# A change to a kernel

A Trainium2 kernel in Tile for eight cores. Each change is traced through the code before it is run; then its result is given, and at the end why.

## The inputs

From the reference program:

~~~python
kernel_name = 'mk_hybrid_d1_jaxref_r4_00306e'
~~~

The reference program's inputs, by name, type and shape, before any split over the cores:

~~~text
L0_attn_a_x: bfloat16 [1, 4096, 256]
L0_attn_a_Wq: bfloat16 [256, 256]
L0_attn_a_Wk: bfloat16 [256, 256]
L0_attn_a_Wv: bfloat16 [256, 256]
L0_attn_a_Wo: bfloat16 [256, 256]
L0_attn_a_bo: bfloat16 [256]
L0_attn_a_denom_bias: bfloat16 [1, 16, 1, 1]
L0_attn_b_q_proj_weight: bfloat16 [256, 256]
L0_attn_b_k_proj_weight: bfloat16 [256, 256]
L0_attn_b_v_proj_weight: bfloat16 [256, 256]
L0_attn_b_o_proj_weight: bfloat16 [256, 256]
L0_ffn_phi_w: bfloat16 [2048, 256]
L0_ffn_phi_b: bfloat16 [2048]
L0_ffn_expert_w: bfloat16 [64, 256, 256]
L0_ffn_expert_b: bfloat16 [64, 256]
~~~

## The kernel

This version passes the check below.

~~~python
from contextlib import ExitStack
import concourse.bass as bass
from concourse import mybir
BF = mybir.dt.bfloat16
F32 = mybir.dt.float32
ACTF = mybir.ActivationFunctionType
ALU = mybir.AluOpType
AX = mybir.AxisListType
ET = mybir.EngineType
G8 = [list(range(8))]
FULL = 0.97
def input_shard_spec():
    m = ("core_a", "core_b", "hbm")
    return {
        "L0_attn_a_denom_bias": (None, m, None, None),
        "L0_ffn_expert_w": (m, None, None),
        "L0_ffn_expert_b": (m, None),
    }
def kernel(tc, ins, outs):
    nc = tc.nc
    V, S, G, PE, SP = nc.vector, nc.scalar, nc.gpsimd, nc.tensor, nc.sync
    out = outs[0]
    PSUM = bass.MemoryType.PSUM
    st = ExitStack()
    const = st.enter_context(tc.tile_pool(name="const", bufs=1))
    work = st.enter_context(tc.tile_pool(name="work", bufs=2))
    psO = st.enter_context(tc.tile_pool(name="psO", bufs=1, space=PSUM))
    pools = {}
    def banks(name, bufs, side=False):
        if "pool" in pools:
            pools.pop("stack").close()
        pools["stack"] = ExitStack()
        pools["side"] = side
        pools["pool"] = pools["stack"].enter_context(tc.tile_pool(name=name, bufs=bufs, space=PSUM))
    turns = [0]
    def mt(shape, dtype, name):
        turns[0] ^= 1
        if turns[0] and pools.get("side"):
            return pools["pool"].tile(shape, dtype, name=name, tag="side")
        return psO.tile(shape, dtype, name=name, tag="misc")
    def bank(shape, dtype=F32):
        return pools["pool"].tile(shape, dtype, name="bank")
    def warm(n, after=None):
        ps = psO.tile([128, 512], F32, name="ops")
        if after is not None:
            PE.matmul(ps[:, 0:128], lhsT=after, rhs=after, start=True, stop=True, skip_group_check=True)
        for _ in range(n):
            PE.matmul(ps[:], lhsT=nomask[:, 0:128], rhs=nomask[:], start=True, stop=True, skip_group_check=True)
    def exchange(dst, src, repeat=None, rearrange=None):
        with tc.collective(replica_groups=G8, shared_outs=[dst], sems=1) as cc:
            (recv,) = cc.sems
            inc = cc.remote_dma_broadcast_einops(
                dst, src, remote_sem=recv, repeat=repeat, rearrange=rearrange
            )
            cc.wait_inc(recv, inc, acquire=[dst])
    pid = SP.partition_id()
    x_sb = [const.tile([128, 256], F32, name="x_sb%d" % t) for t in range(4)]
    x_ld = [const.tile([128, 256], BF, name="x_ld%d" % t) for t in range(4)]
    xv = ins["L0_attn_a_x"][0].rearrange("(t r p) d -> t r p d", r=8, p=128)
    for t in range(4):
        SP.dma_start(out=x_ld[t][:], in_=xv[t, bass.ds(pid, 1)].rearrange("o p d -> (o p) d"))
    wn = {}
    wns = const.tile([128, 8, 2, 256], BF, name="wns", tag="wn")
    for key, nm, eng in (
        ("qA", "L0_attn_a_Wq", S), ("kA", "L0_attn_a_Wk", S), ("vA", "L0_attn_a_Wv", S),
        ("oA", "L0_attn_a_Wo", SP),
        ("qB", "L0_attn_b_q_proj_weight", None), ("kB", "L0_attn_b_k_proj_weight", None),
        ("vB", "L0_attn_b_v_proj_weight", None), ("oB", "L0_attn_b_o_proj_weight", None),
    ):
        t_ = wns[:, len(wn)]
        wn[key] = t_
        if eng is not None:
            eng.dma_start(out=t_, in_=ins[nm][:, :].rearrange("(o p) i -> p o i", p=128))
    phn = const.tile([128, 16, 256], BF, name="phn", tag="XTX")
    phb = const.tile([128, 2048], BF, name="phb")
    G.memset(phb[:], 0.0)
    ew = const.tile([128, 8, 2, 256], BF, name="ew")
    eb = const.tile([128, 2, 256], BF, name="eb")
    def late_loads():
        S.dma_start(out=phn[:], in_=ins["L0_ffn_phi_w"][:, :].rearrange("(o p) i -> p o i", p=128))
        S.dma_start(out=phb[0:1, :], in_=ins["L0_ffn_phi_b"][:].partition_broadcast(1))
        yield 2
        for key, nm in (("qB", "L0_attn_b_q_proj_weight"), ("kB", "L0_attn_b_k_proj_weight"),
                        ("vB", "L0_attn_b_v_proj_weight"), ("oB", "L0_attn_b_o_proj_weight")):
            SP.dma_start(out=wn[key], in_=ins[nm][:, :].rearrange("(o p) i -> p o i", p=128))
        SP.dma_start(out=ew[:], in_=ins["L0_ffn_expert_w"][:, :, :].rearrange("n (k p) h -> p n k h", p=128))
        for n in range(8):
            SP.dma_start(out=eb[32 * (n % 4):32 * (n % 4) + 32, n // 4, :],
                         in_=ins["L0_ffn_expert_b"][n].partition_broadcast(32))
        for t in range(4):
            yield 1
            add_bias(t)
    def add_bias(t):
        G.tensor_tensor(out=x_sb[t][:], in0=x_ld[t][:], in1=bo[:], op=ALU.add)
    bo = const.tile([128, 256], BF, name="bo")
    SP.dma_start(out=bo[:], in_=ins["L0_attn_a_bo"][:].partition_broadcast(128))
    db_ld = const.tile([128, 2], BF, name="db_ld")
    SP.dma_start(out=db_ld[:], in_=ins["L0_attn_a_denom_bias"][0, :, 0, 0].partition_broadcast(128))
    edb = const.tile([128, 2], F32, name="edb")
    def diag_fill(ap, pattern, base):
        G.affine_select(out=ap, in_=ap, pattern=pattern, compare_op=ALU.not_equal, fill=1.0,
                        base=base, channel_multiplier=1)
    ident = const.tile([128, 128], BF, name="ident")
    V.memset(ident[:], 0.0)
    diag_fill(ident[:], [[-1, 128]], 0)
    ones = const.tile([128, 128], BF, name="ones")
    V.memset(ones[:], 1.0)
    mhalf = const.tile([128, 4], F32, name="mhalf")
    V.memset(mhalf[:], -0.5)
    tri = const.tile([128, 4, 128], BF, name="tri")
    V.memset(tri[:], 0.0)
    G.affine_select(out=tri[:], in_=tri[:], pattern=[[0, 4], [1, 128]], compare_op=ALU.is_ge, fill=-1e30,
                    base=0, channel_multiplier=-1)
    nomask = const.tile([128, 512], BF, name="nomask")
    V.memset(nomask[:], 0.0)
    QA = [const.tile([128, 8, 128], BF, name="QA%d" % t) for t in range(2)] * 2
    KA = [const.tile([128, 8, 128], BF, name="KA%d" % t) for t in range(2)] * 2
    VA = [const.tile([128, 8, 2, 32], BF, name="VA%d" % t) for t in range(4)]
    U32 = mybir.dt.uint32
    for t in range(4):
        if t < 2:
            V.memset(QA[t][:].bitcast(U32), 0)
            V.memset(KA[t][:].bitcast(U32), 0)
            for u in range(4):
                V.memset(KA[t][:, :, 32 * u + 16:32 * u + 18], 1.0)
        V.memset(VA[t][:].bitcast(U32), 0)
        G.memset(VA[t][:, :, :, 16:17], 1.0)
    fold = const.tile([128, 64], BF, name="fold")
    G.memset(fold[:], 0.0)
    diag_fill(fold[:], [[-1, 64]], 0)
    diag_fill(fold[:], [[-1, 64]], -64)
    QT = [const.tile([128, 8, 128], BF, name="QT%d" % t) for t in range(4)]
    KT = [const.tile([128, 8, 128], BF, name="KT%d" % t) for t in range(4)]
    S.activation(out=edb[:], in_=db_ld[:], func=ACTF.Exp)
    WT = {a: const.tile([128, 2, 8, 3, 32], BF, name="WT" + a) for a in "AB"}
    WoT = {a: const.tile([32, 8, 256], BF, name="WoT" + a) for a in "AB"}
    phT = const.tile([128, 2, 2048], BF, name="phT")
    def prep_qkv(a):
        for qi, q in enumerate("qkv"):
            w = wn[q + a]
            ps = bank([128, 2, 256], BF) if a == "A" else mt([128, 2, 256], BF, name="wps")
            for i in range(2):
                for o in range(2):
                    PE.transpose(ps[:, i, o * 128:(o + 1) * 128], w[:, o, i * 128:(i + 1) * 128], ident[:])
            src = ps[:].rearrange("p i (s c) -> p i s c", c=32)
            if a == "A":
                S.copy(out=WT[a][:, :, :, qi, :], in_=src)
            else:
                V.tensor_copy(out=WT[a][:, :, :, qi, :], in_=src)
            yield 1
    def prep_o(a):
        w = wn["o" + a]
        for rr in range(2):
            ps = mt([32, 4, 256], BF, name="wps2")
            for r in range(4):
                for o in range(2):
                    PE.transpose(ps[:, r, o * 128:(o + 1) * 128],
                                 w[:, o, (rr * 4 + r) * 32:(rr * 4 + r) * 32 + 32], ident[:])
            V.tensor_copy(out=WoT[a][:, rr * 4:rr * 4 + 4, :], in_=ps[:])
            yield 1
    def prep_phi():
        for i in range(2):
            for h in range(2):
                ps = mt([128, 1024], BF, name="wps3")
                for o in range(8):
                    PE.transpose(ps[:, o * 128:(o + 1) * 128], phn[:, h * 8 + o, i * 128:(i + 1) * 128], ident[:])
                V.tensor_copy(out=phT[:, i, h * 1024:(h + 1) * 1024], in_=ps[:])
                yield 1
    def ln_stats(xin):
        stats = work.tile([128, 6], F32, name="stats")
        mv = work.tile([128, 2], F32, name="mv")
        rstd = work.tile([128, 1], F32, name="rstd")
        V.bn_stats(out=stats[:], in_=xin)
        V.bn_aggr(out=mv[:], in_=stats[:])
        V.tensor_scalar(out=rstd[:], in0=mv[:, 1:2], scalar1=1e-5, scalar2=None, op0=ALU.add)
        G.tensor_tensor(out=rstd[:], in0=rstd[:], in1=mhalf[:, 0:1], op=ALU.pow)
        return mv, rstd
    def ln_norm(t, xin, st_):
        mv, rstd = st_
        xn = work.tile([128, 256], BF, name="xn%d" % t, bufs=1)
        V.tensor_scalar(out=xn[:], in0=xin, scalar1=mv[:, 0:1], scalar2=rstd[:],
                        op0=ALU.subtract, op1=ALU.mult)
        return xn
    def ln_turn(t, xn, ps, eng=None):
        for i in range(2):
            PE.transpose(ps[:, i], xn[:, i * 128:(i + 1) * 128], ident[:])
        xT = work.tile([128, 2, 128], BF, name="xT%d" % t, bufs=1)
        if eng is S:
            S.copy(out=xT[:], in_=ps[:])
        else:
            V.tensor_copy(out=xT[:], in_=ps[:])
        return xT
    RXt = [const.tile([128, 8, 96], BF, name="RX%d" % t) for t in range(2)]
    RX23 = const.tile([128, 8, 2, 96], BF, name="RX23")
    RX = [RXt[0][:], RXt[1][:], RX23[:, :, 0], RX23[:, :, 1]]
    def front_sum(a, t):
        if a == "A":
            return None
        ps = bank([128, 256])
        combine_mm(t, ps[:])
        return ps
    def front_stats(a, t, ps):
        xin = x_ld[t][:]
        if a == "B":
            V.tensor_tensor(out=x_sb[t][:], in0=x_sb[t][:], in1=ps[:], op=ALU.add)
            xin = x_sb[t][:]
        return xin, ln_stats(xin)
    def front_norm(a, t, ps):
        return ln_norm(t, *front_stats(a, t, ps))
    def qkv(a, xT, hf, ps, TXt, eng):
        for i in range(2):
            PE.matmul(ps[:], lhsT=xT[:, i], rhs=WT[a][:, i, 4 * hf:4 * hf + 4].rearrange("p s q c -> p (s q c)"),
                      start=(i == 0), stop=(i == 1))
        dst = TXt[:, 4 * hf:4 * hf + 4, :]
        if eng is S:
            S.copy(out=dst, in_=ps[:].rearrange("p (s c) -> p s c", c=96))
        else:
            V.tensor_copy(out=dst, in_=ps[:].rearrange("p (s c) -> p s c", c=96))
    def front_qkv(a, t, xn, TXt):
        xT = ln_turn(t, xn, bank([128, 2, 128], BF), S)
        if a == "A":
            warm(2)
        for hf in range(2):
            qkv(a, xT, hf, bank([128, 384]), TXt, S)
    def front_rest(a, xs, TX):
        for i in range(2):
            xT = ln_turn(2 + i, xs[i], mt([128, 2, 128], BF, name="xtp"))
            yield 1
            for hf in range(2):
                qkv(a, xT, hf, mt([128, 384], F32, name="qkvps"), TX[:, :, i], V)
                yield 1
        exchange(RX23[:].rearrange("p r t f -> p r (t f)"), TX[:].rearrange("p r t f -> p r (t f)"),
                 rearrange="R p S f -> S p R f")
        yield 4
    def turn(src, dst, t, eng=None):
        ps = bank([128, 8, 128], BF) if t == 0 else mt([128, 8, 128], BF, name="btp")
        for u in range(8):
            PE.transpose(ps[:, u], src[t][:, u], ident[:])
        if eng is S:
            S.copy(out=dst[t][:], in_=ps[:])
        else:
            V.tensor_copy(out=dst[t][:], in_=ps[:])
    def row_max(t, QAv):
        neg = work.tile([128, 128], F32, name="neg", tag="xt", bufs=1)
        V.memset(neg[:], 0.0)
        G.affine_select(out=neg[:], in_=neg[:], pattern=[[-1, 128]], compare_op=ALU.is_ge, fill=-1e30,
                        base=0, channel_multiplier=1)
        for T in range(8):
            for h in range(2):
                rows = slice(32 * h, 32 * h + 16)
                nk = 8 * t + T + 1
                mxs = work.tile([128, 9], F32, name="mxs")
                n = 0
                for k0 in range(0, nk, 4):
                    w = min(4, nk - k0)
                    ps = mt([128, 512], F32, name="rmp")
                    PE.matmul(ps[:, 0:w * 128], lhsT=QT[t][rows, T],
                              rhs=KT[k0 // 8][rows, k0 % 8:k0 % 8 + w].rearrange("p t c -> p (t c)"),
                              start=True, stop=True)
                    if k0 + w == nk:
                        d = slice((w - 1) * 128, w * 128)
                        V.tensor_tensor(out=ps[:, d], in0=ps[:, d], in1=neg[:], op=ALU.add)
                    V.tensor_reduce(out=mxs[:, n:n + 1], in_=ps[:, 0:w * 128], axis=AX.X, op=ALU.max)
                    n += 1
                m = work.tile([128, 1], F32, name="mrow")
                hi = work.tile([128, 2], BF, name="mhi")
                V.tensor_reduce(out=m[:], in_=mxs[:, 0:n], axis=AX.X, op=ALU.max)
                V.tensor_scalar(out=hi[:, 0:1], in0=m[:], scalar1=-1.0, scalar2=None, op0=ALU.mult)
                V.scalar_tensor_tensor(out=hi[:, 1:2], in0=m[:], scalar=-1.0, in1=hi[:, 0:1],
                                       op0=ALU.mult, op1=ALU.subtract)
                for u in range(2):
                    V.tensor_copy(out=QAv[:, T, u, h, 16:18], in_=hi[:])
    def build(a, t):
        QAv = QA[t][:].rearrange("p T (u h c) -> p T u h c", u=2, h=2)
        KAv = KA[t][:].rearrange("p T (u h c) -> p T u h c", u=2, h=2)
        Rq = RX[t][:, :, 0:32].rearrange("p T (h c) -> p T h c", c=16)
        Rk = RX[t][:, :, 32:64].rearrange("p T (h c) -> p T h c", c=16)
        Rv = RX[t][:, :, 64:96].rearrange("p T (h c) -> p T h c", c=16)
        while pending(("build", t - 1)) or t > 1 and pending("front"):
            yield 1
        for u in range(2):
            (V if t == 0 else G).tensor_copy(out=KAv[:, :, u, :, 0:16], in_=Rk)
        for u in range(2):
            if t == 0:
                S.copy(out=QAv[:, :, u, :, 0:16], in_=Rq)
            else:
                G.tensor_copy(out=QAv[:, :, u, :, 0:16], in_=Rq)
        G.tensor_copy(out=VA[t][:, :, :, 0:16], in_=Rv)
        if a == "B" and not slow:
            own = work.tile([128, 8, 2, 16], F32, name="own", tag="thb", bufs=1)
            V.tensor_tensor(out=own[:], in0=Rq, in1=Rk, op=ALU.mult)
            owns = work.tile([128, 8, 2], F32, name="owns", bufs=1)
            V.tensor_reduce(out=owns[:], in_=own[:], axis=AX.X, op=ALU.add)
            for u in range(2):
                V.tensor_scalar(out=QAv[:, :, u, :, 16], in0=owns[:], scalar1=-1.0, scalar2=-240.0,
                                op0=ALU.mult, op1=ALU.add)
        yield 2
        turn(KA, KT, t)
        yield 1
        turn(QA, QT, t, S if t == 0 else None)
        if slow:
            row_max(t, QAv)
            turn(QA, QT, t)
        yield 1
    OS = {}
    CHK = const.tile([128, 960], F32, name="CHK")
    DEN = CHK[:, 0:128].rearrange("p (a j k) -> p a j k", a=2, j=8)
    TOT = CHK[:, 128:192].rearrange("p (j k) -> p j k", j=8)
    SD = CHK[:, 192:704].rearrange("p (a t n) -> p a t n", a=2, t=4)
    SC = CHK[:, 704:960].rearrange("p (a t n) -> p a t n", a=2, t=4)
    slow = False
    queue, other = [], []
    named = {}
    deferred = []
    def flush(due=1 << 30):
        while deferred and deferred[0][0] <= due:
            deferred.pop(0)[1]()
    clock = [0]
    def push(gen, name=None, front=False, to=None):
        ent = [gen, clock[0]]
        to = queue if to is None else to
        if front:
            to.insert(0, ent)
        else:
            to.append(ent)
        if name is not None:
            named[name] = ent
    def drain(name):
        ent = named.pop(name, None)
        for q in (queue, other):
            if ent in q:
                flush()
                for _ in ent[0]:
                    flush()
                q.remove(ent)
    def pending(name):
        return named.get(name) in queue or named.get(name) in other
    balance = [0]
    cols = [0]
    class Counted:
        def matmul(self, out, lhsT, rhs, **kw):
            cols[0] += rhs.free_size() * rhs.partition_size() // 128
            return nc.tensor.matmul(out, lhsT=lhsT, rhs=rhs, **kw)
        def transpose(self, out, in_, idn):
            cols[0] += in_.free_size()
            return nc.tensor.transpose(out, in_, idn)
    PE = Counted()
    def tick(n):
        clock[0] += 1
        tick_steps(n)
    def tick_steps(n):
        before = cols[0]
        flush(clock[0])
        step(queue, True)
        step(other, False)
    def step(q, one):
        before = cols[0]
        for ent in list(q):
            if ent in q and ent[1] <= clock[0]:
                try:
                    ent[1] = clock[0] + (next(ent[0]) or 1)
                except StopIteration:
                    if ent in q:
                        q.remove(ent)
                if one and cols[0] > before:
                    break
    def attention(a):
        ai = "AB".index(a)
        caps = (3, 2) if a == "A" else (3, 3)
        flat = []
        for j in range(8):
            flat.append(("D1", j, 0, None))
            flat.append(("D2", j, 1, None))
            units = [(u % 2, u // 2) for u in range(8 * j)]
            first = 2 if a == "A" else 3
            m = -(-(8 * j + 3 - first) // sum(caps)) if j else 0
            sizes = list(caps) * m
            sizes[0:1] = [first] * len(sizes[0:1])
            if a == "B":
                sizes = [3] * (8 * j // 3) + [8 * j % 3] * (8 * j % 3 > 0)
            spare = sum(sizes) - 8 * j
            for p in range(len(sizes) - 1, 0, -1):
                if spare and sizes[p] == 3:
                    sizes[p] -= 1
                    spare -= 1
            assert sum(sizes) == 8 * j
            b = 0
            for n in sizes:
                grp = sorted(units[b:b + n])
                b += n
                flat.append(("off", j, int(b == n and a == "A"), grp))
            if a == "A" and not sizes:
                flat.append(("off", j, 1, []))
            if sizes or a == "A":
                flat[-1] = ("last",) + flat[-1][1:]
        bufs, b = [], 0
        for gr in flat:
            if gr[0] == "D1" and a == "A":
                b = 0
            bufs.append(b)
            b ^= 1
        def q_ap(g, j, lo, hi=4):
            r0 = 4 * (j % 2)
            return QT[j // 2][32 * g:32 * g + 32, r0 + lo:r0 + hi].rearrange("p t c -> p (t c)")
        def k_ap(g, kt):
            return KT[kt // 8][32 * g:32 * g + 32, kt % 8]
        def pieces(kind):
            if kind == "D1":
                return ([(h, d, 512 * h + 128 * d, 128, d, d + 1) for d in range(4) for h in range(2)]
                        + [(0, 1, 1024, 256, 2, 4)])
            return ([(h, d, 512 * h + off, w, lo, 4) for d, off, w, lo in ((0, 0, 384, 1), (2, 384, 128, 3))
                     for h in range(2)] + [(1, 1, 1024, 256, 2, 4)] * (a == "B"))
        def columns(gr):
            kind, j, gi, units = gr
            if kind in ("D1", "D2"):
                return 1280 if kind == "D1" or a == "B" else 1024
            return 1024 + 256 if gi else 512 * len(units)
        def do_qk(gr, i):
            kind, j, gi, units = gr
            b = bufs[i]
            ps = pools["pool"].tile([128, 512 * caps[b]], F32, name="sps%d" % b)
            if kind in ("off", "last"):
                for i, (h, kt) in enumerate(units):
                    g = (2 * kt + h) % 4
                    PE.matmul(ps[:, i * 512:(i + 1) * 512], lhsT=k_ap(g, kt), rhs=q_ap(g, j, 0),
                              start=True, stop=True, skip_group_check=True)
                if gi:
                    PE.matmul(ps[:, 1024:1280], lhsT=k_ap(3, 4 * j + 1), rhs=q_ap(3, j, 2), start=True, stop=True,
                              skip_group_check=True)
                return ps
            for h, d, off, w, lo, hi in pieces(kind):
                g = h + 2 * (w == 256)
                PE.matmul(ps[:, off:off + w], lhsT=k_ap(g, 4 * j + d), rhs=q_ap(g, j, lo, hi),
                          start=(off == 1024 or d == 0), stop=(kind == "D2" or w == 256), skip_group_check=True)
            if kind == "D1":
                for hh in range(2):
                    PE.matmul(ps[:, 512 * hh:512 * hh + 512], lhsT=ident[:],
                              rhs=tri[:].rearrange("p d c -> p (d c)"), start=False, stop=True, skip_group_check=True)
            return ps
        def vmax(o, i0, i1):
            V.tensor_tensor(out=o, in0=i0, in1=i1, op=ALU.max)
        def do_exp(gr, ps):
            kind, j, gi, units = gr
            n = columns(gr)
            pt = work.tile([128, 1536], BF, name="pt", bufs=5)
            lo = 0 if units is None or units else 1024
            S.activation(out=pt[:, lo:n], in_=ps[:, lo:n], func=ACTF.Exp, scale=0.25)
            return pt
        M, held = {}, {}
        def do_max(gr, pt):
            kind, j, gi, units = gr
            if kind == "D1":
                held["acc"] = work.tile([128, 2048], BF, name="acc")
                held["D1"] = pt
                held["live"] = set()
                M[j] = held["acc"][:, 512:1536].rearrange("p (h q) -> p h q", h=2)
                return
            m, acc, live = M[j], held["acc"], held["live"]
            if kind == "D2":
                d1 = held.pop("D1")
                t1 = d1[:, 0:1024].rearrange("p (h q) -> p h q", h=2)
                d2 = pt[:, 0:1024].rearrange("p (h q) -> p h q", h=2)
                vmax(m[:, :, 128:512], t1[:, :, 128:512], d2[:, :, 0:384])
                V.tensor_copy(out=m[:, :, 0:128], in_=t1[:, :, 0:128])
                vmax(m[:, 0, 256:512], m[:, 0, 256:512], d1[:, 1024:1280])
                vmax(m[:, :, 384:512], m[:, :, 384:512], d2[:, :, 384:512])
                return
            if gi:
                vmax(m[:, 1, 256:512], m[:, 1, 256:512], pt[:, 1024:1280])
            hs = [h for h, _ in units]
            if not hs:
                return
            lo = 512 if hs[0:2] == [0, 1] else 0
            n = 512 * len(hs)
            x = {0: 0, 1: 1536}.get(hs[1] if len(hs) == 3 else None)
            if x is not None and x not in live:
                live.add(x)
                vmax(acc[:, 512:1536], acc[:, 512:1536], pt[:, 512 - lo:1536 - lo])
                V.tensor_copy(out=acc[:, x:x + 512], in_=pt[:, x - lo:x - lo + 512])
            else:
                vmax(acc[:, lo:lo + n], acc[:, lo:lo + n], pt[:, 0:n])
            if kind == "last":
                for x in sorted(live):
                    h = x // 1536
                    vmax(m[:, h], m[:, h], acc[:, x:x + 512])
        def do_pv(gr, pt, ops, started):
            kind, j, gi, units = gr
            if kind in ("off", "last"):
                lst = [((2 * kt + h) % 4, h, kt, i * 512, 512, 0, 4) for i, (h, kt) in enumerate(units)]
                if gi:
                    lst.append((1 + 2 * (j > 0), 1, 4 * j + 1, 1024, 256, 2, 4))
            else:
                lst = [(h + 2 * (j > 0 and w != 128), h, 4 * j + d, off, w, lo, hi) for h, d, off, w, lo, hi in pieces(kind)]
            for g, h, kt, off, w, lo, hi in lst:
                PE.matmul(ops[32 * g:32 * g + 32, 128 * lo:128 * hi], lhsT=VA[kt // 8][:, kt % 8, h],
                          rhs=pt[:, off:off + w], start=g not in started, stop=True,
                          skip_group_check=True)
                started.add(g)
        def finish(j, osb):
            rows = 64 if j == 0 else 128
            yield 1
            fps = mt([128, 4, 2, 32], F32, name="fps")
            for t in range(4):
                PE.matmul(fps[:, t], lhsT=osb[0:rows, t * 128:(t + 1) * 128], rhs=fold[0:rows], start=True, stop=True)
            on = work.tile([128, 4, 2, 32], F32, name="on")
            V.tensor_copy(out=on[:], in_=fps[:])
            den = DEN[:, ai, j].rearrange("p (t h) -> p t h", h=2)
            G.tensor_copy(out=den, in_=on[:, :, :, 16])
            rden = work.tile([128, 4, 2], F32, name="rden")
            if a == "A":
                yield 2
                mps = mt([128, 2, 4, 128], BF, name="mps")
                for h in range(2):
                    for t in range(4):
                        PE.transpose(mps[:, h, t], M[j][:, h, t * 128:(t + 1) * 128], ident[:])
                pm = work.tile([128, 2, 4], F32, name="pm")
                V.tensor_reduce(out=pm[:], in_=mps[:], axis=AX.X, op=ALU.max)
                tot = TOT[:, j].rearrange("p (t h) -> p t h", h=2)
                for h in range(2):
                    V.scalar_tensor_tensor(out=tot[:, :, h], in0=pm[:, h], scalar=edb[:, h:h + 1],
                                           in1=on[:, :, h, 16], op0=ALU.mult, op1=ALU.add)
                V.reciprocal(out=rden[:], in_=tot)
            else:
                V.reciprocal(out=rden[:], in_=on[:, :, :, 16])
            ob = work.tile([128, 4, 2, 16], BF, name="ob")
            V.tensor_tensor(out=ob[:], in0=on[:, :, :, 0:16],
                            in1=rden[:].unsqueeze(3).broadcast_to([128, 4, 2, 16]), op=ALU.mult)
            yield 3 if a == "A" else 2
            tps = mt([32, 4, 128], BF, name="tps")
            for t in range(4):
                PE.transpose(tps[:, t], ob[:, t].rearrange("p h c -> p (h c)"), ident[:])
            if j % 2 == 0:
                OS[j // 2] = work.tile([32, 8, 128], BF, name="OS")
            V.tensor_copy(out=OS[j // 2][:, 4 * (j % 2):4 * (j % 2) + 4], in_=tps[:])
        pss = {}
        def qk(i):
            for t in range(1, flat[i][1] // 2 + 1):
                if t > 1:
                    drain("front")
                drain(("build", t))
            pss[i] = do_qk(flat[i], i)
        qk(0)
        qk(1)
        ops, started = None, None
        for i, gr in enumerate(flat):
            kind, j = gr[0:2]
            pt = do_exp(gr, pss.pop(i))
            if i + 2 < len(flat):
                qk(i + 2)
            if ops is None:
                ops, started = psO.tile([128, 512], F32, name="ops"), set()
            do_pv(gr, pt, ops, started)
            fill = min(4, -(balance[0] // 128))
            if fill > 0:
                PE.matmul(ops[0:32, 0:128 * fill], lhsT=VA[0][:, 0, 0], rhs=nomask[:, 0:128 * fill], start=False,
                          stop=True, skip_group_check=True)
                balance[0] += 128 * fill
            before = cols[0]
            end = kind == "last" or kind == "D2" and j == 0 and a == "B"
            if end:
                rows = 64 if j == 0 else 128
                osb = work.tile([128, 512], BF, name="osb")
                V.tensor_copy(out=osb[0:rows], in_=ops[0:rows])
                ops = None
            if a == "A":
                do_max(gr, pt)
            if end:
                if j >= 2:
                    drain(("finish", j - 2))
                drain(("finish", j - 1))
                push(finish(j, osb), ("finish", j), front=True)
                if j % 2:
                    if j < 7:
                        push(post(a, j // 2), ("post", j // 2))
                        if j == 3:
                            push(early(a), "early")
                            if a == "A" and not slow:
                                push(prep_qkv("B"))
                                push(prep_o("B"))
            tick(1)
            side = cols[0] - before
            exp_ns, pe_ns = 210 + 0.73 * columns(gr), 750 + 0.55 * side
            balance[0] = min(600, balance[0] + side + 128 * len(gr[3] or "0123") + 512
                             - int(FULL * max(exp_ns, pe_ns)))
        drain(("finish", 7))
        OT = spread(3)
        while queue or other or deferred:
            tick(1)
        return OT
    E = [const.tile([128, 2048], BF, name="E%d" % t) for t in range(4)]
    D = E[0:3] + [const.tile([128, 2048], BF, name="D3")]
    CT = const.tile([128, 16, 4, 128], BF, name="CT")
    xns = {}
    ys = []
    xTs = {}
    def logits(ps, xT, q):
        for i in range(2):
            PE.matmul(ps[:], lhsT=xT[:, i], rhs=phT[:, i, q * 512:(q + 1) * 512], start=(i == 0), stop=False)
        PE.matmul(ps[:], lhsT=ones[:], rhs=phb[:, q * 512:(q + 1) * 512], start=False, stop=True)
    def project(a, t, OT, ps):
        for r in range(8):
            PE.matmul(ps, lhsT=OT[:, r], rhs=WoT[a][:, r], start=(r == 0), stop=(r == 7))
        V.tensor_tensor(out=x_sb[t][:], in0=x_sb[t][:], in1=ps, op=ALU.add)
    def spread(t):
        OT = work.tile([32, 8, 128], BF, name="OT")
        exchange(OT[:], OS[t][:], rearrange="R p S f -> S p R f")
        return OT
    def expo(t, q, ps):
        if slow:
            shifted_exp(t, q, ps)
        else:
            S.activation(out=E[t][:, q * 512:(q + 1) * 512], in_=ps, func=ACTF.Exp)
    def post(a, t):
        ai = "AB".index(a)
        while pending(("finish", 2 * t + 1)):
            yield 1
        drain(("finish", 2 * t + 1))
        drain(("prep_o", a))
        OT = spread(t)
        yield 5
        ps = mt([128, 256], F32, name="opps")
        project(a, t, OT, ps[:])
        st_ = ln_stats(x_sb[t][:])
        yield 2
        xns[t] = xn = ln_norm(t, x_sb[t][:], st_)
        yield 2
        xTs[t] = ln_turn(t, xn, mt([128, 2, 128], BF, name="xtp"))
        drain("prep_phi")
        yield 1
        for q in range(4):
            ps = mt([128, 512], F32, name="lps2")
            logits(ps, xTs[t], q)
            deferred.append((clock[0] + (2 if a == "A" else 1), lambda q=q, ps=ps: expo(t, q, ps[:])))
            yield 1
        yield 2
        push(post_b(a, t), ("post_b", t), to=other)
    def post_b(a, t):
        ai = "AB".index(a)
        while any(pending((p, u)) for p in ("post", "post_b", "turn") for u in range(t)):
            yield 1
        eng = V if a == "B" else G
        Ev = E[t][:].rearrange("p (n k) -> p n k", k=32)
        Dv = D[t][:].rearrange("p (n k) -> p n k", k=32)
        Cn = cn[t] = work.tile([128, 2048], BF, name="Cn", bufs=1)
        Ec = E[t]
        if slow:
            Ec = Cn
            shifted_exp_c(t, Cn)
        Ecv, Cv = (z[:].rearrange("p (n k) -> p n k", k=32) for z in (Ec, Cn))
        with nc.allow_low_precision("softmax sums"):
            c1 = work.tile([128, 1024], BF, name="c1", tag="s1", bufs=1)
            for q in range(2):
                w = slice(512 * q, 512 * q + 512)
                eng.tensor_tensor(out=c1[:, w], in0=Ec[:, w], in1=Ec[:, 1024 + 512 * q:1536 + 512 * q], op=ALU.add)
                yield 1
            c2 = work.tile([128, 512], BF, name="c2", bufs=1)
            eng.tensor_tensor(out=c2[:], in0=c1[:, 0:512], in1=c1[:, 512:1024], op=ALU.add)
            yield 1
            s1 = work.tile([128, 64, 16], BF, name="s1", bufs=1)
            for q in range(2):
                e = slice(32 * q, 32 * q + 32)
                eng.tensor_tensor(out=s1[:, e], in0=Ev[:, e, 0:16], in1=Ev[:, e, 16:32], op=ALU.add)
                yield 1
            s2 = work.tile([128, 64, 8], BF, name="s2", bufs=1)
            eng.tensor_tensor(out=s2[:], in0=s1[:, :, 0:8], in1=s1[:, :, 8:16], op=ALU.add)
            V.tensor_reduce(out=SC[:, ai, t], in_=c2[:].rearrange("p (n k) -> p k n", k=32), axis=AX.X, op=ALU.add)
            rsc = work.tile([128, 32], BF, name="rsc")
            V.reciprocal(out=rsc[:], in_=SC[:, ai, t])
            yield 2
            V.tensor_reduce(out=SD[:, ai, t], in_=s2[:], axis=AX.X, op=ALU.add)
            rsd = work.tile([128, 64], F32, name="rsd")
            V.reciprocal(out=rsd[:], in_=SD[:, ai, t])
            for q in range(4):
                e = slice(16 * q, 16 * q + 16)
                G.tensor_tensor(out=Cv[:, e], in0=Ecv[:, e], in1=rsc[:].unsqueeze(1).broadcast_to([128, 16, 32]),
                                op=ALU.mult)
                yield 1
            for q in range(4):
                e = slice(16 * q, 16 * q + 16)
                G.tensor_tensor(out=Dv[:, e], in0=Ev[:, e], in1=rsd[:, e].unsqueeze(2).broadcast_to([128, 16, 32]),
                                op=ALU.mult)
                yield 1
        push(turn_both(t), ("turn", t))
    def turn_both(t):
        for h in range(2):
            turn_c(t, h)
            yield 1
    def post_last(a, OT):
        ai = "AB".index(a)
        t = 3
        warm(5, OS[3][:, 0])
        ps = bank([128, 256])
        project(a, t, OT, ps[:])
        warm(7)
        xns[t] = xn = ln_norm(t, x_sb[t][:], ln_stats(x_sb[t][:]))
        xTs[t] = ln_turn(t, xn, bank([128, 2, 128], BF))
        XT_ = const.tile([128, 8, 512], BF, name="XT_", tag="XTX")
        Ev = E[t][:].rearrange("p (n k) -> p n k", k=32)
        Dv = D[t][:].rearrange("p (n k) -> p n k", k=32)
        rsd = work.tile([128, 64], F32, name="rsd")
        warm(2)
        for q in range(4):
            ps = bank([128, 512])
            logits(ps, xTs[t], q)
            expo(t, q, ps[:])
        for q in range(4):
            e = slice(16 * q, 16 * q + 16)
            V.tensor_reduce(out=SD[:, ai, t, e], in_=Ev[:, e], axis=AX.X, op=ALU.add)
            V.reciprocal(out=rsd[:, e], in_=SD[:, ai, t, e])
            (G if q == 1 else V).tensor_tensor(out=Dv[:, e], in0=Ev[:, e],
                                              in1=rsd[:, e].unsqueeze(2).broadcast_to([128, 16, 32]), op=ALU.mult)
        for q in range(4):
            for s_ in (2 * q, 2 * q + 1):
                ps = bank([128, 512])
                for u in range(2):
                    c = 2 * s_ + u
                    for i, tt in enumerate((2, 3)):
                        PE.matmul(ps[:, 256 * u:256 * u + 256], lhsT=D[tt][:, c * 128:(c + 1) * 128], rhs=xns[tt][:],
                                  start=(i == 0), stop=(i == 1), skip_group_check=True)
                if s_ in (3, 7):
                    V.tensor_copy(out=XT_[:, s_], in_=ps[:])
                else:
                    S.copy(out=XT_[:, s_], in_=ps[:])
        XR = const.tile([128, 8, 512], BF, name="XR", tag="XR")
        exchange(XR[:], XT_[:], rearrange="R p S f -> S p R f")
        return XR
    xe = const.tile([128, 512], F32, name="xe")
    def early(a):
        while any(pending((p, t)) for t in range(2) for p in ("post", "post_b", "turn")):
            yield 1
        XT_ = const.tile([128, 8, 512], BF, name="XT_", tag="XTX")
        XR = const.tile([128, 8, 512], BF, name="XR", tag="XR")
        yield 2
        for s_ in range(8):
            ps = mt([128, 2, 256], F32, name="xps")
            for u in range(2):
                c = 2 * s_ + u
                for t in range(2):
                    PE.matmul(ps[:, u], lhsT=D[t][:, c * 128:(c + 1) * 128], rhs=xns[t][:], start=(t == 0), stop=(t == 1))
            V.tensor_copy(out=XT_[:, s_], in_=ps[:].rearrange("p u d -> p (u d)"))
            yield 1
        exchange(XR[:], XT_[:], rearrange="R p S f -> S p R f")
        yield 5
        ps = mt([128, 512], F32, name="xes")
        for r in range(8):
            PE.matmul(ps[:], lhsT=ident[:], rhs=XR[:, r], start=(r == 0), stop=(r == 7))
        V.tensor_copy(out=xe[:], in_=ps[:])
    mcs = {}
    def shifted_exp(t, q, ps):
        md = work.tile([128, 16], F32, name="md")
        lt = work.tile([128, 512], F32, name="lt", tag="xt", bufs=1)
        V.tensor_reduce(out=md[:], in_=ps[:].rearrange("p (n k) -> p n k", k=32), axis=AX.X, op=ALU.max)
        V.tensor_tensor(out=lt[:].rearrange("p (n k) -> p n k", k=32), in0=ps[:].rearrange("p (n k) -> p n k", k=32),
                        in1=md[:].unsqueeze(2).broadcast_to([128, 16, 32]), op=ALU.subtract)
        S.activation(out=E[t][:, q * 512:(q + 1) * 512], in_=lt[:], func=ACTF.Exp)
        mq = work.tile([128, 32], F32, name="mq")
        V.tensor_reduce(out=mq[:], in_=ps[:].rearrange("p (n k) -> p k n", k=32), axis=AX.X, op=ALU.max)
        if q == 0:
            mcs[t] = work.tile([128, 32], F32, name="mc")
            V.tensor_copy(out=mcs[t][:], in_=mq[:])
        else:
            V.tensor_tensor(out=mcs[t][:], in0=mcs[t][:], in1=mq[:], op=ALU.max)
    def shifted_exp_c(t, dst):
        for q in range(4):
            ps = mt([128, 512], F32, name="lps2")
            logits(ps, xTs[t], q)
            lt = work.tile([128, 512], F32, name="lt", tag="xt", bufs=1)
            V.tensor_tensor(out=lt[:].rearrange("p (n k) -> p n k", k=32),
                            in0=ps[:].rearrange("p (n k) -> p n k", k=32),
                            in1=mcs[t][:].unsqueeze(1).broadcast_to([128, 16, 32]), op=ALU.subtract)
            S.activation(out=dst[:, q * 512:(q + 1) * 512], in_=lt[:], func=ACTF.Exp)
    cn = {}
    def sums_c(t, eng):
        Cn = cn[t] = work.tile([128, 2048], BF, name="Cn", bufs=1)
        Ec = E[t]
        if slow:
            Ec = Cn
            shifted_exp_c(t, Cn)
        c1 = work.tile([128, 1024], BF, name="c1", tag="s1", bufs=1)
        eng.tensor_tensor(out=c1[:], in0=Ec[:, 0:1024], in1=Ec[:, 1024:2048], op=ALU.add)
        c2 = work.tile([128, 512], BF, name="c2", bufs=1)
        eng.tensor_tensor(out=c2[:], in0=c1[:, 0:512], in1=c1[:, 512:1024], op=ALU.add)
        return c2
    def scale_c(ai, t, c2, eng):
        V.tensor_reduce(out=SC[:, ai, t], in_=c2[:].rearrange("p (n k) -> p k n", k=32), axis=AX.X, op=ALU.add)
        rsc = work.tile([128, 32], BF, name="rsc")
        V.reciprocal(out=rsc[:], in_=SC[:, ai, t])
        eng.tensor_tensor(
            out=cn[t][:].rearrange("p (n k) -> p n k", k=32),
            in0=(cn[t] if slow else E[t])[:].rearrange("p (n k) -> p n k", k=32),
            in1=rsc[:].unsqueeze(1).broadcast_to([128, 64, 32]), op=ALU.mult)
    def turn_c(t, h):
        ps = mt([128, 8, 128], BF, name="ctp")
        for c in range(8):
            PE.transpose(ps[:, c], cn[t][:, (8 * h + c) * 128:(8 * h + c + 1) * 128], ident[:])
        V.tensor_copy(out=CT[:, 8 * h:8 * h + 8, t], in_=ps[:])
    def post_c_last(a):
        with nc.allow_low_precision("softmax sums"):
            scale_c("AB".index(a), 3, sums_c(3, V), V)
    def turn_c_last():
        for h in range(2):
            ps = bank([128, 8, 128], BF)
            for c in range(8):
                PE.transpose(ps[:, c], cn[3][:, (8 * h + c) * 128:(8 * h + c + 1) * 128], ident[:])
            S.copy(out=CT[:, 8 * h:8 * h + 8, 3], in_=ps[:])
    def experts2(a, XR):
        yb = work.tile([128, 512], BF, name="yb", bufs=1)
        warm(10)
        sp = bank([128, 2, 256])
        for r in range(8):
            PE.matmul(sp[:].rearrange("p u d -> p (u d)"), lhsT=ident[:], rhs=XR[:, r], start=(r == 0), stop=(r == 7))
        xt = work.tile([128, 2, 256], F32, name="xt", bufs=1)
        V.tensor_tensor(out=xt[:].rearrange("p u d -> p (u d)"), in0=sp[:].rearrange("p u d -> p (u d)"), in1=xe[:],
                        op=ALU.add)
        V.tensor_scalar(out=xt[:], in0=xt[:], scalar1=-33000.0, scalar2=65000.0, op0=ALU.max, op1=ALU.min)
        stats = work.tile([128, 2, 6], F32, name="stats2")
        mv = work.tile([128, 2, 2], F32, name="mv2")
        rstd = work.tile([128, 2], F32, name="rstd2")
        for u in range(2):
            V.bn_stats(out=stats[:, u], in_=xt[:, u])
            V.bn_aggr(out=mv[:, u], in_=stats[:, u])
        V.tensor_scalar(out=rstd[:], in0=mv[:, :, 1], scalar1=1e-5, scalar2=None, op0=ALU.add)
        G.tensor_tensor(out=rstd[:], in0=rstd[:], in1=mhalf[:, 0:2], op=ALU.pow)
        for u in range(2):
            V.tensor_scalar(out=xt[:, u], in0=xt[:, u], scalar1=mv[:, u, 0:1], scalar2=rstd[:, u:u + 1],
                            op0=ALU.subtract, op1=ALU.mult)
        thb = work.tile([128, 2, 256], BF, name="thb", bufs=1)
        S.activation(out=thb[:], in_=xt[:], func=ACTF.Tanh)
        turn_c_last()
        warm(6)
        tp = bank([128, 2, 256], BF)
        for i in range(2):
            for u in range(2):
                PE.transpose(tp[:, i, u * 128:(u + 1) * 128], thb[:, u, i * 128:(i + 1) * 128], ident[:])
        thT = work.tile([128, 2, 256], BF, name="thT", bufs=1)
        V.tensor_copy(out=thT[:], in_=tp[:])
        warm(2)
        yp = bank([128, 2, 256])
        for n in range(8):
            for i in range(2):
                PE.matmul(yp[32 * (n % 4):32 * (n % 4) + 32, n // 4], lhsT=thT[:, i, n * 32:(n + 1) * 32],
                          rhs=ew[:, n, i], start=(i == 0), stop=(i == 1), skip_group_check=True)
        V.tensor_tensor(out=yb[:], in0=yp[:].rearrange("p u d -> p (u d)"), in1=eb[:].rearrange("p u d -> p (u d)"), op=ALU.add)
        YR = const.tile([128, 8, 512], BF, name="YR", tag="XR")
        exchange(YR[:], yb[:], repeat="R p f -> S p R f")
        ys.append(YR)
        warm(16)
    def in_range(dst):
        ok = work.tile([128, 960], BF, name="ok", tag="s1", bufs=1)
        V.tensor_scalar(out=ok[:], in0=CHK[:], scalar1=1e35, scalar2=None, op0=ALU.is_le)
        V.scalar_tensor_tensor(out=ok[:], in0=CHK[:], scalar=1e-30, in1=ok[:], op0=ALU.is_ge, op1=ALU.mult)
        okm = work.tile([128, 1], BF, name="okm")
        V.tensor_reduce(out=okm[:], in_=ok[:], axis=AX.X, op=ALU.min)
        V.tensor_scalar(out=dst, in0=okm[:].broadcast_to([128, 2]), scalar1=0.5, scalar2=None, op0=ALU.is_lt)
    def out_of_range(flags):
        ps = mt([128, 8], F32, name="flp")
        PE.matmul(ps[:], lhsT=ones[:], rhs=flags, start=True, stop=True)
        fl = work.tile([128, 1], F32, name="fl")
        V.tensor_reduce(out=fl[:], in_=ps[:], axis=AX.X, op=ALU.add)
        fi = work.tile([128, 1], mybir.dt.int32, name="fi")
        V.tensor_copy(out=fi[:], in_=fl[:])
        return nc.values_load(fi[0:1, 0:1], min_val=0, max_val=1024)
    def combine_mm(t, ps):
        Y = ys[-1][:].rearrange("p r (u d) -> p r u d", u=2)
        for c in range(16):
            PE.matmul(ps, lhsT=CT[:, c, t], rhs=Y[:, c // 2, c % 2], start=(c == 0), stop=(c == 15))
    def network():
        for a in "AB":
            TX = [work.tile([128, 8, 96], BF, name="TX%d" % t, bufs=1) for t in range(2)]
            TX23 = work.tile([128, 8, 2, 96], BF, name="TX23", bufs=1)
            if a == "A":
                banks("tail0", 6)
            with tc.manual_schedule(engines={ET.PE, ET.DVE, ET.Activation}):
                if a == "A":
                    if slow:
                        for t in range(4):
                            add_bias(t)
                    else:
                        warm(7)
                        for _ in prep_qkv("A"):
                            pass
                        warm(2)
                sums = [front_sum(a, t) for t in range(2)]
                xs = [front_norm(a, t, sums[t]) for t in range(2)]
                for t in range(2):
                    front_qkv(a, t, xs[t], TX[t][:])
                    exchange(RX[t], TX[t][:], rearrange="R p S f -> S p R f")
                sums += [front_sum(a, t) for t in range(2, 4)]
                warm(4 if a == "A" else 1)
                for _ in build(a, 0):
                    pass
                sts = [front_stats(a, t, sums[t]) for t in range(2, 4)]
                xs = [ln_norm(t, *sts[t - 2]) for t in range(2, 4)]
            push(build(a, 1), ("build", 1))
            push(front_rest(a, xs, TX23), "front")
            for t in range(2, 4):
                push(build(a, t), ("build", t))
            if a == "A" and not slow:
                push(late_loads(), to=other)
                push(prep_o("A"), ("prep_o", "A"))
                push(prep_phi(), "prep_phi")
            banks("psS" + a, 1, side=(a == "A"))
            with tc.manual_schedule(engines={ET.PE, ET.Activation, ET.DVE, ET.Pool}):
                OT = attention(a)
            banks("tail" + a, 6)
            with tc.manual_schedule(engines={ET.PE, ET.DVE}):
                XR = post_last(a, OT)
                post_c_last(a)
                experts2(a, XR)
        ov = out[0].rearrange("(t r p) d -> t p r d", r=8, p=128)
        fo = [work.tile([128, 514], BF, name="fo%d" % i, bufs=1) for i in range(2)]
        FO = [const.tile([128, 8, 514], BF, name="FO%d" % i, tag=("XTX", "wn")[i]) for i in range(2)]
        V.memset(fo[0][:, 512:514], 0.0)
        in_range(fo[1][:, 512:514])
        for i in range(2):
            for h in range(2):
                t = 2 * i + h
                ps = bank([128, 256])
                combine_mm(t, ps[:])
                V.tensor_tensor(out=fo[i][:, 256 * h:256 * h + 256], in0=x_sb[t][:], in1=ps[:], op=ALU.add)
            exchange(FO[i][:], fo[i][:], repeat="R p f -> S p R f")
            for h in range(2):
                (SP, S)[h].dma_start(out=ov[2 * i + h], in_=FO[i][:, :, 256 * h:256 * h + 256])
        pools["stack"].close()
        pools.clear()
        return FO[1][:, :, 512]
    bad = out_of_range(network())
    slow = True
    with tc.If(bad > 0):
        network()
    st.close()
~~~

## The check

Each version is built for the chip and then run in the instruction-level simulator with its race detector on. The run must end, and the outputs must be finite and agree with the reference within bounds. A version can fail by a data race, a semaphore race, a deadlock, NaN or inf, wrong values, a read of memory that it has not written, or a refusal by the build. The simulator fills memory that was never written with NaN and refuses most reads of bytes that still belong to an earlier tile. Tile gives a tile its slot at its first write; tiles of one tag take their slots in the order in which the code first writes them, while other ready work may be reordered; a deadlock over slots is found when the kernel is built.

## Change 1, to the kernel above

~~~diff
--- before.py
+++ after.py
@@ -216,14 +216,15 @@
             S.copy(out=dst, in_=ps[:].rearrange("p (s c) -> p s c", c=96))
         else:
             V.tensor_copy(out=dst, in_=ps[:].rearrange("p (s c) -> p s c", c=96))
-    def front_qkv(a, t, xn, TXt):
-        xT = ln_turn(t, xn, bank([128, 2, 128], BF), S)
-        if a == "A":
-            warm(2)
-        for hf in range(2):
-            qkv(a, xT, hf, bank([128, 384]), TXt, S)
     def front_rest(a, xs, TX):
         for i in range(2):
+            if i and a == "B":
+                ps = mt([128, 256], F32, name="cps")
+                for lo in range(0, 16, 8):
+                    combine_mm(3, ps[:], lo, lo + 8)
+                    yield 1
+                xs[1] = front_norm(a, 3, ps)
+                yield 2
             xT = ln_turn(2 + i, xs[i], mt([128, 2, 128], BF, name="xtp"))
             yield 1
             for hf in range(2):
@@ -623,10 +624,10 @@
         st_ = ln_stats(x_sb[t][:])
         yield 2
         xns[t] = xn = ln_norm(t, x_sb[t][:], st_)
-        yield 2
+        yield 3 if a == "A" else 2
         xTs[t] = ln_turn(t, xn, mt([128, 2, 128], BF, name="xtp"))
         drain("prep_phi")
-        yield 1
+        yield 3 if a == "A" else 1
         for q in range(4):
             ps = mt([128, 512], F32, name="lps2")
             logits(ps, xTs[t], q)
@@ -860,9 +861,9 @@
         fi = work.tile([128, 1], mybir.dt.int32, name="fi")
         V.tensor_copy(out=fi[:], in_=fl[:])
         return nc.values_load(fi[0:1, 0:1], min_val=0, max_val=1024)
-    def combine_mm(t, ps):
+    def combine_mm(t, ps, lo=0, hi=16):
         Y = ys[-1][:].rearrange("p r (u d) -> p r u d", u=2)
-        for c in range(16):
+        for c in range(lo, hi):
             PE.matmul(ps, lhsT=CT[:, c, t], rhs=Y[:, c // 2, c % 2], start=(c == 0), stop=(c == 15))
     def network():
         for a in "AB":
@@ -882,15 +883,33 @@
                         warm(2)
                 sums = [front_sum(a, t) for t in range(2)]
                 xs = [front_norm(a, t, sums[t]) for t in range(2)]
-                for t in range(2):
-                    front_qkv(a, t, xs[t], TX[t][:])
-                    exchange(RX[t], TX[t][:], rearrange="R p S f -> S p R f")
-                sums += [front_sum(a, t) for t in range(2, 4)]
-                warm(4 if a == "A" else 1)
-                for _ in build(a, 0):
+                first = build(a, 0)
+                xT = ln_turn(0, xs[0], bank([128, 2, 128], BF), S)
+                warm(2)
+                for hf in range(2):
+                    qkv(a, xT, hf, bank([128, 384]), TX[0][:], S)
+                exchange(RX[0], TX[0][:], rearrange="R p S f -> S p R f")
+                if a == "B":
+                    sums.append(bank([128, 256]))
+                    combine_mm(2, sums[2][:], 0, 8)
+                xT = ln_turn(1, xs[1], bank([128, 2, 128], BF), S)
+                if a == "B":
+                    combine_mm(2, sums[2][:], 8, 16)
+                else:
+                    warm(2)
+                next(first)
+                for hf in range(2):
+                    qkv(a, xT, hf, bank([128, 384]), TX[1][:], S)
+                exchange(RX[1], TX[1][:], rearrange="R p S f -> S p R f")
+                warm(3 if a == "A" else 1)
+                for _ in first:
                     pass
-                sts = [front_stats(a, t, sums[t]) for t in range(2, 4)]
-                xs = [ln_norm(t, *sts[t - 2]) for t in range(2, 4)]
+                sts = front_stats(a, 2, sums[-1])
+                if a == "A":
+                    sts3 = front_stats(a, 3, None)
+                xs[0] = ln_norm(2, *sts)
+                if a == "A":
+                    xs[1] = ln_norm(3, *sts3)
             push(build(a, 1), ("build", 1))
             push(front_rest(a, xs, TX23), "front")
             for t in range(2, 4):
~~~

### Trace

1. The hunks, in order.
 - `front_qkv` is removed. `front_rest` gains, for `i == 1` and `a == "B"`, a PSUM tile `cps` from `mt`, two half `combine_mm(3, ...)` calls with a `yield 1` after each, then `front_norm(a, 3, ps)`.
 - `post` waits longer in its yields for "A" only.
 - `combine_mm` takes `lo, hi`.
 - `network` unrolls the front: `first = build(a, 0)`, `next(first)` before the second qkv pair, `sums[2]` formed in two halves in a `bank`, block 3's sum left to `front_rest` in "B", and `xs[0]`, `xs[1]` reassigned.

2. `combine_mm(lo, hi)`. Flags are `start=(c == 0)`, `stop=(c == 15)`. Halves 0..7 and 8..15 give one start and one stop, so the sum is that of the old loop provided the same bank is held throughout.

3. `sums[2]` in "B". Pool `tailA` has 6 banks. First writes run: sum 0, sum 1, turn 0, two qkv tiles, `sums[2]` (sixth), then turn 1, two qkv tiles, and KA and QA turns from `build(a, 0)`. Is a reuse of the sixth bank forced before `front_stats(a, 2, sums[-1])`? Five tiles follow, and the earlier five are all read by then: sums 0 and 1 by `front_norm`, the rest by copies written directly after them. The transposes between the two halves go to another bank, so a bit clear from `first_mm`, which the Trainium skill's PSUM page confines to the bank and quadrants written, does not reach the open sum.

4. `next(first)`. In `build(a, 0)`, `pending(("build", -1))` is False and `t > 1` is False, so the first `next` emits the K, Q and V copies from `RX[0]`, up to `yield 2`. They follow `exchange(RX[0], ...)` in program order. The Q copy on ScalarE precedes the copies into `TX[1]`; of the two exchanges it waits for exchange 0 only, and exchange 0 on any core needs `TX[0]` and not `TX[1]`. No cycle across cores arises. `for _ in first` then does the turns.

5. Names. In "A", `sums` is `[None, None]`, `sums[-1]` is None, and `front_stats` ignores it. Two `mv`/`rstd` pairs are live with `bufs=2`. In "B", `xs[1]` still names block 1's tile until `front_rest` assigns `xs[1] = front_norm(a, 3, ps)`, ahead of `ln_turn(2 + i, xs[i], ...)`. The list is shared, so the assignment is seen there.

6. `ys[-1]` and `CT` are now read inside attention "B". Could `early("B")` reuse tag `XR` first? It is pushed at the end of j = 3; `qk` for j = 4 has t = 2 and calls `drain("front")` two groups before that. `turn_c(0)` writes `CT[:, ..., 0]`, while `combine_mm(3)` reads index 3. Both keep the order intended.

7. Now `cps`. It comes from `mt`. In attention "B", `banks("psS" + a, 1, side=(a == "A"))` makes `side` False, so every `mt` call returns `psO.tile(..., tag="misc")`, and `psO` has `bufs=1`: one slot. PSUM is full: caps (3, 3) take 6 banks, `ops` one, `misc` one. The generator yields twice while `cps` is still to be written and read. Question: does another generator write a `misc` tile between?

8. The scheduler: `step(queue, True)` stops after the first entry that used TensorE, each entry running when due. Groups of "B" are i = 0 D1 j0, 1 D2 j0, 2 D1 j1, 3 D2 j1, 4 and 5 off, 6 last of j1 (8 units as 3, 3, 2), 7 D1 j2. Let Tn be the n-th tick; the queue starts as build1, front, build2, build3.
 - T1 (i = 0): build1 does its copies, due T3; front does `ln_turn(2)`, due T2, break.
 - T2 (i = 1): `end` holds (`D2`, j 0, "B"), finish(0) is pushed in front and yields 1, due T3. Front does qkv half 0, due T3, break.
 - T3 (i = 2): finish(0) does `fps`, yields 2, due T5, break.
 - T4 (i = 3): build1 turns KA, break.
 - T5 (i = 4): finish(0) does `tps` and ends, break.
 - i = 5: `qk(7)` is j = 2, so t = 1 only: `drain(("build", 1))`, with no drain of front. T6: front does qkv half 1, due T7, break.

9. T7 (i = 6, `last` of j1): `push(finish(j, osb), ("finish", j), front=True)`, then post(0) at the tail. Queue: finish(1), front, build2, build3, post(0). finish(1) makes its first `yield 1`, due T8, with no TensorE work. Front resumes with `i == 1`: `cps = mt(...)`, `combine_mm(3, ps[:], 0, 8)`, `yield 1`, due T8, break.

10. T8 (i = 7): finish(1) stands first and is due: `fps = mt([128, 4, 2, 32], F32, name="fps")`, then `PE.matmul(fps[:, t], ...)`. The break leaves front unserved. T9: finish(1) is due T10 (`yield 2`), so front issues `combine_mm(3, ps[:], 8, 16)`.
 TensorE's written order is thus cps half 1, fps, cps half 2. `fps` takes the single `misc` slot at its first write, so it needs `cps` released; `cps` is released only after half 2 and the add in `front_stats`. Half 2 stands behind `fps` on TensorE, inside `manual_schedule(engines={ET.PE, ...})`, which names TensorE among the engines whose order is kept.

11. Could something finish front between T7 and T8? At i = 7, `qk(9)` is j = 2: t = 1 only. The loop's own `drain(("finish", ...))` runs only at an `end`, and i = 7 is D1. `flush` runs deferred exponentials, and none exists yet. The gap stays open.

12. Does the existing code hold a `misc` tile the same way? `lps2` spans a yield, but its reader is deferred to `clock + 1` in "B" and flushed before the next queue step, and the break keeps other queued TensorE work out of that tick. `fps`, `tps`, `xtp` and `qkvps` are read before their next yield. `cps` has no such guard. At T10 finish(1)'s `tps` would again come before front's `front_norm`.

13. Weighing. The front unroll, flags, names and tag lifetimes hold. The `cps` tile is certain to be interrupted by `fps` at T8, since Python generator order is fixed at trace time. With one slot and TensorE order kept, `fps` waits on `cps` and `cps` waits behind `fps`. The forecast is a slot deadlock found while the kernel is built.

Verdict before the run: it deadlocks (chance of passing: 5 in 100).

### Result

The version deadlocked.

~~~text
concourse.bass_interp.DeadlockException: Deadlock detected!
Tile fps_3060 (needed by I-3061, InstMatmult from kernel.py::344) is waiting for a slot of tag 'misc' of pool 'psO' (bufs=1); all of that tag's slots are held by cps_3035.
If the tiles on a line above must be live at the same time, raise bufs= for their tag or give some of them another tag.
Core 0, ins I-3062, InstMatmult from kernel.py::344 deadlocked waiting for instruction I-3061, InstMatmult from kernel.py::344 to start in instruction I-3062
Core 0, ins I-3063, InstMatmult from kernel.py::344 deadlocked waiting for instruction I-3061, InstMatmult from kernel.py::344 to start in instruction I-3063
Core 0, ins I-3066, InstTensorCopy from kernel.py::507 deadlocked waiting for instruction I-3064, InstMatmult from kernel.py::344 to complete in instruction I-3066
Core 0, ins I-3066, InstTensorCopy from kernel.py::507 deadlocked waiting for instruction I-3061, InstMatmult from kernel.py::344 to complete in instruction I-3066
Core 0, ins I-3066, InstTensorCopy from kernel.py::507 deadlocked waiting for instruction I-3062, InstMatmult 
~~~

## Trying a fix

Step 10 found it: fps_3060, first written by I-3061, waits for the one slot of 'misc' in 'psO', held by cps_3035, whose second half and reader stand behind it. The repair can complete and read cps without a yield, as `fps`, `tps`, `xtp` and `qkvps` are.

~~~diff
--- before.py
+++ after.py
@@ -223,5 +223,4 @@
                 for lo in range(0, 16, 8):
                     combine_mm(3, ps[:], lo, lo + 8)
-                    yield 1
                 xs[1] = front_norm(a, 3, ps)
                 yield 2
~~~

Both halves of cps and the add in front_stats now come in one generator step, so no other misc tile can be written while it is open, and PSUM still counts eight banks. The yield 2 after front_norm stays, when front has no misc tile live and xn3 is in SBUF. Front ends well before the drain for j = 4. What remains is a later fault, perhaps in the slow branch, that the deadlock hid. Chance of passing: 86 in 100.

The patched version passed the check.

The run confirms that, with no yield inside the `cps` loop, the version passes the whole check; it was not run on a chip. The fault is cured, since `cps` is now filled and read in one step. The removed `yield 1` ran twice, so the patch gives up two gaps in which `finish` could place its TensorE work: one between the halves and one between the second half and `front_norm`. By step 12, the second gap too would have let a `misc` tile in before `cps` was read. The pass does not show that the longer yields in `post` are needed.

## Why change 1 failed

The deciding rule is the one-slot tag together with the kept TensorE order: a tile on such a tag must be filled and read before another generator writes one, wherever the rest of its filling or its read would stand, on an engine whose order is kept, behind that write or behind work that waits for it. Before the change, block 3's sum was formed in a `bank` in the front part of `network`, outside the queue. The build stops while the instructions are being ordered, so no program exists and nothing reaches a chip.

The trace in hindsight. The forecast of the trace was right, by the real cause. Steps 7 to 10 decided it.

Step 12 is incomplete rather than false: the listing leaves out `opps`, `xps`, `btp` and others; these too are read before their next yield, so its conclusion stands. The numbers of steps 8 to 11 hold on recount: the groups of j = 1 are 3, 3, 2, and T7 is i = 6. Step 3's "Five tiles follow" holds for the first pass; with `slow` set, `build(a, 0)` turns QA a second time, so six follow. In step 6 `drain("front")` runs two groups before the first group of j = 4 but only one before the push of `early`; the order it needs holds. Step 4 leaves out the VectorE products of "B" that the first `next` also emits.

The message confirms the holder and the waiter; which `finish` was meant is likely `finish(1)`, since no j is printed. The conclusions of steps 3 to 6 are borne out by the patched version, which keeps the lines they rest on and removes only a `yield 1` from the `cps` loop.

To carry over. When work on a one-slot PSUM tag is moved into a generator that yields, check that the tile's last read comes before every yield at which another generator can write a tile of that tag on the same in-order engine.
